# A change to a kernel

A Trainium2 kernel in raw Bass. Each change is traced through the code before it is run; then its result is given, and at the end why.

## The inputs

The reference program's inputs, by name, type and shape:

~~~text
x: float32 [4, 512, 256]
ctx_1024: float32 [4, 512, 256]
mask_SxS2_bk1: bool [512, 512]
L0_xattn_Wq: float32 [256, 256]
L0_xattn_bq: float32 [256]
L0_xattn_Wk: float32 [256, 256]
L0_xattn_bk: float32 [256]
L0_xattn_Wv: float32 [256, 256]
L0_xattn_bv: float32 [256]
L0_xattn_Wo: float32 [256, 256]
L0_xattn_bo: float32 [256]
L0_ffn_W1: float32 [8, 256, 1024]
L0_ffn_b1: float32 [8, 1024]
L0_ffn_W2: float32 [8, 1024, 256]
L0_ffn_b2: float32 [8, 256]
L0_ffn_Wr: float32 [256, 8]
L0_ffn_br: float32 [8]
L1_xattn_wq_w: float32 [256, 1024]
L1_xattn_wq_b: float32 [1024]
L1_xattn_wk_w: float32 [256, 1024]
L1_xattn_wk_b: float32 [1024]
L1_xattn_wv_w: float32 [256, 1024]
L1_xattn_wv_b: float32 [1024]
L1_xattn_mk: float32 [1, 128, 1024]
L1_xattn_mv: float32 [1, 128, 1024]
L1_xattn_wo_w: float32 [1024, 256]
L1_xattn_wo_b: float32 [256]
L1_ffn_qweights: int32 [6, 256, 256]
L1_ffn_scales: float32 [6, 256, 16]
L1_ffn_biases: float32 [6, 256]
L1_ffn_lora_a: float32 [6, 32, 256]
L1_ffn_lora_b: float32 [6, 256, 32]
L1_ffn_ln_gamma: float32 [3, 256]
L1_ffn_ln_beta: float32 [3, 256]
~~~

## The kernel

This version passes the check below. Parts that the changes do not touch are left out, as marked.

~~~python
from contextlib import ExitStack
import concourse.bass as bass
from concourse import mybir
F32 = mybir.dt.float32
F32R = mybir.dt.float32r
BF16 = mybir.dt.bfloat16
I32 = mybir.dt.int32
U32 = mybir.dt.uint32
U8 = mybir.dt.uint8
ALU = mybir.AluOpType
ACT = mybir.ActivationFunctionType
AX = mybir.AxisListType.X
P = 128
B, S, D = 4, 512, 256
NT = S // P
DC = D // P
N_TILES = B * NT
# ... lines 18 to 25 left out
H1, DK = 16, 64
MEM = P
PAIRS = H1 // 2
KT1 = NT + 1
# ... lines 30 to 40 stand in the diff
    def at(self, b, n):
        assert isinstance(b, int) or self.first * self.per + self.before + n > 0
        return b * self.per + (self.before + n)
    def wait(self, eng, b, n):
        at = self.at(b, n)
        if not isinstance(at, int) or at > 0:
            eng.wait_ge(self.sem, at)
    def wait_apart(self, eng, b, n, met, at):
        value = self.at(b, n)
        if not isinstance(value, int):
            value = eng.to_reg(value)
        eng.wait_ge(met, at)
        eng.wait_ge(self.sem, value)
def attention0(nc, x_all, A, held):
    with ExitStack() as ctx:
        def sb(name, shape, dt=F32):
            return ctx.enter_context(nc.sbuf_tensor("a0_" + name, shape, dt))
        def ps(name, shape, dt=F32):
            return ctx.enter_context(nc.psum_tensor("a0_" + name, shape, dt))
        def sem(name):
            return ctx.enter_context(nc.semaphore("a0_" + name))
        M_BANKS = 3
# ... lines 63 to 68 left out
        ident = sb("ident", [P, P])
# ... lines 70 to 90 left out
        probs = sb("probs", [P, 4, 2, S])
# ... lines 92 to 95 left out
        o_norm = sb("o_norm", [P, NG0, S])
        p_s = ps("p_s", [P, 2, 2, S])
        p_m = ps("p_m", [P, M_BANKS, S])
# ... lines 99 to 157 left out
        def _(sp):
# ... lines 159 to 171 left out
            def stack(b, half):
                at = 8 * (half % 2)
                for n, (stack, parts) in enumerate(halves):
                    split_ready.wait(sp, b, 2 * half + n + 1)
                    for k, part in enumerate(parts):
                        sp.dma_start(stack[DH0 * k:DH0 * (k + 1), at:at + G0, :].bitcast(F32),
                                     part[0:P // 2, n, :].bitcast(F32)).then_inc(stacked[0].sem, 16)
            def stack_last(half):
                at = 8 * (half % 2) + G0
                for n, (stack, parts) in enumerate(halves):
                    for k, part in enumerate(parts):
                        sp.dma_start(stack[DH0 * k:DH0 * (k + 1), at:at + G0, :].bitcast(F32),
                                     part[P // 2:P, n, :].bitcast(F32)).then_inc(stacked[1].sem, 16)
            def bring_maxima(b, g):
                nm_ready.wait(sp, b, g + 1)
                at = G0 * (g % NG0)
# ... lines 188 to 209 left out
        def _(pool):
# ... lines 211 to 226 left out
            def bias(b):
# ... lines 228 to 238 left out
        def _(act):
# ... lines 240 to 244 left out
            def project(b, half, n, m):
                split_ready.wait(act, b, 2 * half + n - 1)
                for count in stacked:
                    count.wait(act, b, 16 * 6 * half)
                at = half % 2
# ... lines 250 to 253 left out
            def exps(b, g, j):
# ... lines 255 to 257 left out
                act.activation(probs[:, j % 4, :, :], p_s[:, j % 2, :, :], ACT.Exp).then_inc(exp_done.sem, 1)
            def read_output(b, g):
                pv_done.wait(act, b, NT * (g + 1))
                act.activation(o_norm[:, g, :], p_o[:], ACT.Copy).then_inc(o_read.sem, 1)
# ... lines 262 to 291 left out
        def _(dve):
            bv_slots = bv[:].rearrange("p (h s) -> p h s", s=SLOT)
            def begin_norm(b):
# ... lines 295 to 303 left out
                dve.tensor_scalar(rstd[:], mean_var[:, :, 1], EPS, None, ALU.add).then_inc(stats_done.sem, 1)
# ... lines 305 to 317 left out
            def values(b, fill, i):
                m = fill.bank()
                m_full.wait(dve, b, fill.n)
                dve.tensor_tensor(v[:, 2 * i:2 * i + 2, :, 0:DH0], m.rearrange("p (t h d) -> p t h d", t=2, h=H0),
                                  bv_slots[:, :, 0:DH0].unsqueeze(1).broadcast_to([P, 2, H0, DH0]),
                                  ALU.add).then_inc(m_free.sem, 1)
            def split(b, half, n):
                hi_ready.wait(dve, b, 2 * half + n + 1)
                if n == 0:
                    for count in stacked:
                        count.wait(dve, b, 16 * 6 * half)
# ... lines 329 to 340 left out
            def normalize(b, fill, freed, g):
# ... lines 342 to 347 left out
                dve.tensor_tensor(o_norm[:, g, :], o_norm[:, g, :], recip[:], ALU.mult).then_inc(norm_ready.sem, 1)
# ... lines 349 to 420 left out
        def _(pe):
            class Banks(Fill):
# ... lines 423 to 425 left out
                def free(self, count=m_free, n=None):
                    if len(self.readers) >= M_BANKS:
                        before, at = self.readers[-M_BANKS]
                        before.wait(pe, self.b, at)
# ... lines 430 to 443 left out
            def project(b, banks, half, n):
# ... lines 445 to 451 left out
                at = P * (half % 2)
# ... lines 453 to 556 left out
            with pe.Fori(0, B - 1) as b:
                turn(b, True)
            turn(B - 1, False)
class Attention1Weights:
# ... lines 561 to 563 left out
    def __init__(self, nc, ctx):
        def sb(name, shape):
            return ctx.enter_context(nc.sbuf_tensor("a1_" + name, shape, F32))
        each, lins = DC * self.HD, NLIN * DC * D
        space = sb("space", [P, 3 * each])
        assert 3 * each == 2 * lins
# ... lines 570 to 577 left out
        self.stats = sb("row_stats", [P, N_TILES, 6])
        self.mean_var = sb("row_mean_var", [P, N_TILES, 2])
        self.rstd = sb("row_rstd", [P, N_TILES])
        self.ffn_in = ctx.enter_context(nc.semaphore("a1_ffn_in"))
        self.bqk = sb("bqk", [P, 2, PAIRS])
        self.loaded = ctx.enter_context(nc.semaphore("a1_weights_in"))
# ... lines 584 to 592 left out
def mixture_attention1(nc, x_all, A, held):
    with ExitStack() as ctx:
        def sb(name, shape, dt=F32):
            return ctx.enter_context(nc.sbuf_tensor("a1_" + name, shape, dt))
        def ps(name, shape, dt=F32):
            return ctx.enter_context(nc.psum_tensor("a1_" + name, shape, dt))
# ... lines 599 to 606 stand in the diff
        BRING, RANK = 3, 2
        QUERY_PARTS, KEY_PARTS = 3, 5
        assert PAIRS % HELD == 0
        wq, wk, wv, bv, bo, bqk = held.wq, held.wk, held.wv, held.bv, held.bo, held.bqk
        with ExitStack() as until_experts_end:
            w1, w2 = (until_experts_end.enter_context(nc.sbuf_tensor("a1_" + name, shape, F32))
                      for name, shape in (("w1", [P, RING, DC, FF]), ("w2", [P, RING, FC, D])))
# ... lines 614 to 617 left out
        probs = sb("probs", [P, KT1, 2, S])
        back = probs[:, 0:NT].rearrange("p k i (t d) -> p (k i t) d", d=D)
        xn_all = back
        o_norm = sb("o_norm", [P, PAIRS, S])
        e_xn_t = o_norm[:, 0:4].rearrange("p (u c) n -> p u c n", u=2)
        zeros = o_norm[:, 4:7].rearrange("p a n -> p (a n)")
        xn = o_norm[:, PAIRS - 2:PAIRS, :].rearrange("p a (t d) -> p (a t) d", d=D)
        v = sb("v", [P, 2, NT, 2 * P])
# ... lines 626 to 647 stand in the diff
        br = sb("br", [P, E])
        ident = sb("ident", [P, P])
        ones = sb("ones", [P, P])
        minus_half = sb("minus_half", [P, NT])
        e_stats, e_mean_var, e_rstd = held.stats, held.mean_var, held.rstd
        top = sb("top", [P, N_TILES])
        e_total = sb("e_total", [P, N_TILES])
        chosen = sb("chosen", [P, N_TILES])
        ends = sb("ends", [P, 2, 2 * E])
        first = sb("first", [P, E])
        slot_f = sb("slot_f", [P, N_TILES])
        owner_f = sb("owner_f", [P, TILES])
        b1 = sb("b1", [P, RING, FC])
# ... lines 661 to 673 left out
        neg_max = sb("neg_max", [2 * NT, P], F32R)
        recip = sb("recip", [P, S])
        p_s = ps("p_s", [P, 2, 2, S])
        M_BANKS = 3
# ... lines 678 to 702 stand in the diff
                 ("out", "score", "score", "maximum", "maximum", "maximum", "times_v", "value"),
                 ("out", "score", "score", "maximum", "maximum", "maximum", "times_v", "value"),
                 ("out", "score", "score", "maximum", "maximum", "times_v", "rows"),
                 ("out", "score", "maximum", "maximum", "total", "score", "turn", "times_v"))
        ROW_FILLS = 2
        PER_MAX = 2 * (NT + 1)
        def steps(p, kt, ahead, behind):
            for what in STEPS[kt]:
                if what == "value" and (p % 2 or p == PAIRS - 2 and not ahead):
                    continue
                if what == "rows" and (p != PAIRS - 4 or not ahead):
# ... lines 714 to 722 left out
        FILLS = {"query": 1, "key": 1, "maximum": 1, "turn": 1, "value": 1, "rows": ROW_FILLS, "out": 1, "total": 1}
        DVE_FILLS = {"maximum": 1, "value": 1, "rows": ROW_FILLS, "out": 1, "total": 1}
# ... lines 725 to 732 left out
        assert PER % M_BANKS == 0
# ... lines 734 to 756 left out
        OPENING = (("key", 0), ("values", 0), ("key", 1), ("values", 1), ("key", 2), ("rows", 0), ("query", 0), ("query", 1),
                   ("maxima", 0), ("query", 2), ("maxima", 1))
        OPENING_FILLS = {"values": 1, "rows": ROW_FILLS, "maxima": PER_MAX + 1}
# ... lines 760 to 765 left out
        class Fill:
            def __init__(self, start=0):
                self.n = start
            def bank(self):
                self.n += 1
                return p_m[:, (BASE + self.n - 1) % M_BANKS, :]
# ... lines 772 to 774 left out
        def _(sp):
            sp.dma_start(wr[:], A["L0_wr"]).then_inc(e_loaded, 16)
            sp.dma_start(br[:], A["L0_br"].partition_broadcast(P)).then_inc(e_loaded, 16)
            for dst, src in ((xn_t[:].rearrange("p c n -> p (c n)"), A["L1_mk"]), (mem_v[:], A["L1_mv"])):
# ... lines 779 to 807 stand in the diff
                                 (hi[0:P:2], hi[1:P:2], lo[0:P:2], lo[1:P:2])):
# ... lines 809 to 819 stand in the diff
                                 part[:, n, :].bitcast(F32)).then_inc(landed, 16)
            def stack_key(p, n, landed):
                s = 2 * (p % HELD)
                for dst, part in zip(key_halves(k_hl, lambda half, i: half[:, s + i, :]),
                                     (hi[0:P:2], hi[1:P:2], lo[0:P:2], lo[1:P:2])):
                    sp.dma_start(dst.bitcast(F32), part[:, n, :].bitcast(F32)).then_inc(landed, 16)
# ... lines 826 to 852 left out
                stack_key(p, KEY_AT[p], k_first[p])
            for p in range(BRING):
                split_ready.wait(sp, -1, 2 * PAIRS + BRING + p + 1)
# ... lines 856 to 862 stand in the diff
                turn(b, True)
            turn(B - 1, False)
        @block.gpsimd
        def _(pool):
            pool.memset(zeros[:], 0.0).then_inc(e_filled, 1)
            pool.memset(ident[:], 0.0)
# ... lines 869 to 875 left out
            pool.affine_select(out=ident[:], in_=ident[:], compare_op=ALU.not_equal, fill=1.0, base=0,
# ... lines 877 to 885 left out
            pool.iota(expert_id[:], pattern=[[0, N_TILES], [1, E]], base=-E, channel_multiplier=0,
                      allow_small_or_imprecise_dtypes=True)
            pool.iota(steps_of[:], pattern=[[0, E], [CT, STEPS_OF]], base=0, channel_multiplier=0,
                      allow_small_or_imprecise_dtypes=True)
            pool.iota(tile_id[:], pattern=[[1, TILES], [0, E]], base=0, channel_multiplier=0,
                      allow_small_or_imprecise_dtypes=True).then_inc(e_consts, 1)
            pool.wait_ge(cleared, 16 * ZERO_PARTS)
            pool.wait_ge(slots_ready, 1)
            for t in range(N_TILES):
                pool.indirect_dma_start(out=A["x_slots"], out_offset=bass.IndirectOffsetOnAxis(ap=slot[:, t:t + 1], axis=0),
# ... lines 896 to 906 stand in the diff
            def bias(b):
                xn_ready.wait(pool, b, 1 + 1)
                xb = x_all[:, bass.ds((b + 1) * NT, NT), :]
                pool.tensor_tensor(xb, xb, bo[:].unsqueeze(1).broadcast_to([P, NT, D]), ALU.add)\
                    .then_inc(biased.sem, 1)
            def add_tile(b, p, kt):
# ... lines 913 to 915 left out
                pool.tensor_tensor(probs[:, kt], probs[:, kt - 1], probs[:, kt], ALU.add)\
                    .then_inc(tile_added.sem, 1)
            def turn(b, ahead):
                for p in range(PAIRS):
                    if ahead and p == PAIRS - 5:
                        invert_deviation(b)
                    if not ahead and p == PAIRS - 1:
                        pool.wait_ge(f_stats_done, 3)
                        r = e_rstd[:, 0:N_TILES - NT].rearrange("p (u t) -> p u t", t=NT)
                        pool.tensor_tensor(r, r, minus_half[:].unsqueeze(1).broadcast_to([P, B - 1, NT]), ALU.pow)
                    for kt in range(1, KT1):
                        add_tile(b, p, kt)
# ... lines 928 to 934 stand in the diff
                pool.indirect_dma_start(out=back[:, t, :], out_offset=None, in_=A["y_slots"],
                                        in_offset=bass.IndirectOffsetOnAxis(ap=slot[:, t:t + 1], axis=0))\
                    .then_inc(gathered[t // NT], 16)
            bias(-1)
            turn(0, True)
            with pool.Fori(1, B - 1) as b:
# ... lines 941 to 943 left out
        def _(act):
            for u in range(B):
                act.wait_ge(e_turned_rows, u + 1)
                if u >= 2:
                    act.wait_ge(l_full, u - 1)
                for c in range(DC):
                    last = act.activation(e_xn_t[:, u % 2, c, :], p_h[:, 2 * (u % 2) + c, :], ACT.Copy)
# ... lines 951 to 968 stand in the diff
                if isinstance(b, int) and b == 0 and p == BRING:
                    for landed in q_first:
                        act.wait_ge(landed, 16 * QUERY_PARTS)
                    for landed in k_first:
                        act.wait_ge(landed, 16 * KEY_PARTS)
                act.activation(hi[:, n, :], m, ACT.Identity, bias=bqk[:, n, p % PAIRS:p % PAIRS + 1])\
                   .then_inc(hi_ready.sem, 1)
            def exps(b, p, kt, total):
# ... lines 977 to 981 left out
                act.activation(probs[:, kt, :, :], p_s[:, (KT1 * p + kt) % 2, :, :], ACT.Exp).then_inc(exp_done.sem, 1)
            def read_output(b, p):
                pv_done.wait(act, b, KT1 * (p + 1))
                norm_ready.wait(act, b, p - 1)
                act.activation(o_raw[:, p % 2, :], p_o[:], ACT.Copy).then_inc(o_read.sem, 1)
# ... lines 987 to 1010 left out
            def open_project(n, p, at, freed):
# ... lines 1012 to 1015 left out
                act.activation(hi[:, at, :], m, ACT.Identity, bias=bqk[:, n, p:p + 1]).then_inc(hi_ready.sem, 1)
# ... lines 1017 to 1033 left out
        def _(dve):
            def measure(u):
# ... lines 1036 to 1043 left out
                dve.tensor_scalar(e_rstd[:, NT * u:NT * (u + 1)], e_mean_var[:, NT * u:NT * (u + 1), 1], EPS, None,
                                  ALU.add).then_inc(e_stats_done, 1)
# ... lines 1046 to 1066 left out
            step(dve.tensor_tensor(logits[:], p_l[:], br[:].unsqueeze(1).broadcast_to([P, N_TILES, E]), ALU.add))
# ... lines 1068 to 1075 left out
            step(dve.tensor_reduce(e_total[:], e_exps[:], AX, ALU.add))
            dve.reciprocal(gate[:], e_total[:])
            dve.wait_ge(ranked, 1)
            step(dve.tensor_copy(upto[:, 0, N_TILES:, :], p_rank_sum.rearrange("p (t e) -> p t e", e=E)))
            for k in range(4):
                was, now = upto[:, k % 2], upto[:, (k + 1) % 2]
                step(dve.tensor_tensor(now[:, N_TILES:, :], was[:, N_TILES:, :],
                                       was[:, N_TILES - (1 << k):2 * N_TILES - (1 << k), :], ALU.add))
            counts = upto[:, 0, 2 * N_TILES - 1, :]
            step(dve.tensor_tensor(over[:], counts.unsqueeze(2).broadcast_to([P, E, STEPS_OF]), steps_of[:], ALU.is_gt))
            step(dve.tensor_reduce(ends[:, 0, E:], over[:], AX, ALU.add))
            for k in range(3):
                was, now = ends[:, k % 2], ends[:, (k + 1) % 2]
                step(dve.tensor_tensor(now[:, E:], was[:, E:], was[:, E - (1 << k):2 * E - (1 << k)], ALU.add))
            step(dve.tensor_scalar(first[:], ends[:, 1, E - 1:2 * E - 1], float(CT), None, ALU.mult))
            step(dve.tensor_tensor(place[:], upto[:, 0, N_TILES - 1:2 * N_TILES - 1, :],
                                   first[:].unsqueeze(1).broadcast_to([P, N_TILES, E]), ALU.add))
            step(dve.tensor_tensor(place[:], p_rank.rearrange("p (t e) -> p t e", e=E), place[:], ALU.add))
            step(dve.tensor_tensor(place[:], place[:], one_hot[:], ALU.mult))
            step(dve.tensor_reduce(slot_f[:], place[:], AX, ALU.add))
            dve.tensor_copy(slot[:], slot_f[:]).then_inc(slots_ready, 1)
            step(dve.tensor_tensor(past[:], tile_id[:], ends[:, 1, E:].unsqueeze(1).broadcast_to([P, TILES, E]),
                                   ALU.is_ge))
            step(dve.tensor_reduce(owner_f[:], past[:], AX, ALU.add))
            dve.tensor_scalar(owner[:], owner_f[:], float(E - 1), None, ALU.min).then_inc(owner_ready, 1)
            dve.wait_ge(held.loaded, held.LOADS)
            dve.wait_ge(loaded, 16 * 2)
            flat = lambda t: t[:].rearrange("p c n -> p (c n)")
            dve.tensor_scalar(bqk[:, 0, :], bqk[:, 0, :], DK ** -0.5, None, ALU.mult).then_inc(bqk_ready, 1)
            dve.tensor_scalar(wq[:], wq[:], DK ** -0.5, None, ALU.mult).then_inc(scaled, 1)
# ... lines 1106 to 1120 stand in the diff
                    dve.scalar_tensor_tensor(out=x_all[:, t, :], in0=back[:, t, :], scalar=gate[:, t:t + 1],
                                             in1=x_all[:, t, :], op0=ALU.mult, op1=ALU.add).then_inc(combined, 1)
            def begin_norm(b):
                xb = x_all[:, bass.ds((b + 1) * NT, NT), :]
# ... lines 1125 to 1132 left out
                dve.tensor_scalar(rstd[:], mean_var[:, :, 1], EPS, None, ALU.add).then_inc(stats_done.sem, 1)
            def end_norm(b):
                xb = x_all[:, bass.ds((b + 1) * NT, NT), :]
# ... lines 1136 to 1147 left out
            def values(b, fill, group, half):
# ... lines 1149 to 1151 left out
                dve.tensor_tensor(v[:, group % 2, 2 * half:2 * half + 2, :], m.rearrange("p (t d) -> p t d", t=2),
                                  cols.unsqueeze(1).broadcast_to([P, 2, 2 * P]), ALU.add).then_inc(m_free.sem, 1)
# ... lines 1154 to 1185 left out
            def normalize(b, p, m, n, freed):
# ... lines 1187 to 1191 left out
                dve.tensor_tensor(o_norm[:, p % PAIRS, :], o_raw[:, p % 2, :], recip[:], ALU.mult).then_inc(norm_ready.sem, 1)
            def add_output(b, fill, t, back):
# ... lines 1194 to 1198 left out
                dve.tensor_tensor(xb[:, t, :], xb[:, t, :], m[:, 0:D], ALU.add).then_inc(m_free.sem, 1)
            def measure_ahead(b):
# ... lines 1201 to 1209 left out
                dve.tensor_scalar(e_rstd[:, 0:N_TILES - NT], e_mean_var[:, 0:N_TILES - NT, 1], EPS, None,
                                  ALU.add).then_inc(f_stats_done, 1)
# ... lines 1212 to 1220 left out
            def add_lora(b, fill, lin):
# ... lines 1222 to 1225 left out
                dve.tensor_tensor(w, w, m.rearrange("p (c d) -> p c d", c=DC), ALU.add).then_inc(m_free.sem, 1)
# ... lines 1227 to 1286 left out
            for what, p in OPENING:
# ... lines 1288 to 1297 left out
                elif what == "query":
# ... lines 1299 to 1301 left out
                    elif p == 1:
                        combine(2)
                        combine(3)
                        dve.wait_ge(combined, N_TILES)
# ... lines 1306 to 1311 left out
            with dve.Fori(1, B - 1) as b:
# ... lines 1313 to 1315 left out
        def _(pe):
            def turn_tokens(u):
# ... lines 1318 to 1320 left out
                for t in range(NT):
                    for c in range(DC):
                        mm = pe.transpose(p_h[:, 2 * (u % 2) + c, P * t:P * (t + 1)],
                                          xn_all[:, NT * u + t, P * c:P * (c + 1)], ident[:])
# ... lines 1325 to 1337 left out
                    turn_tokens(u + 1)
                score_rows(u)
            pe.wait_ge(hot_ready, 1)
            hot = one_hot[:].rearrange("p t e -> p (t e)")
# ... lines 1342 to 1375 stand in the diff
                    self.b, self.freed, self.readers = b, freed, list(readers)
                def free(self, count=m_free, n=None):
                    if len(self.readers) >= M_BANKS:
                        before, at = self.readers[-M_BANKS]
                        before.wait(pe, self.b, at)
# ... lines 1381 to 1387 left out
            def turn_rows(b, banks):
                xn_ready.wait(pe, b, 1 + 1)
                each = NT // ROW_FILLS
                for i in range(ROW_FILLS):
                    m = banks.free()
                    for c in range(DC):
                        for k in range(each):
                            mm = pe.transpose(m[:, (c * each + k) * P:(c * each + k + 1) * P],
                                              xn[:, each * i + k, c * P:(c + 1) * P], ident[:])
                    done(mm)
            def project(b, banks, p, n):
# ... lines 1399 to 1405 left out
                at = P * (p % PAIRS)
                for c in range(DC):
                    mm = pe.matmul(m, w[:, c, at:at + P], src[:, c, :], start=(c == 0), stop=(c == DC - 1))
                done(mm)
            def values(b, banks, group, half):
                m = banks.free()
                at = 2 * P * (group % 4)
                for i in range(2):
                    t = 2 * half + i
# ... lines 1415 to 1418 left out
            def maximum(b, banks, p, i, first=None):
                head, t = i % 2, i // 2
                s = 2 * (p % HELD) + head
                rows = slice(DK * head, DK * (head + 1))
# ... lines 1423 to 1485 left out
            def lora(banks, lin):
                m = banks.free()
                rows = slice(LR * (lin // 2), LR * (lin // 2 + 1))
# ... lines 1489 to 1584 left out
def feed_forward1(nc, x_all, A, held):
    with ExitStack() as ctx:
        def sb(name, shape, dt=F32):
            return ctx.enter_context(nc.sbuf_tensor("f1_" + name, shape, dt))
        def ps(name, shape, dt=F32):
            return ctx.enter_context(nc.psum_tensor("f1_" + name, shape, dt))
        def sem(name):
            return ctx.enter_context(nc.semaphore("f1_" + name))
        BLOCKS = NLIN // 2
        w = held.scale
        bias = sb("bias", [P, NLIN, D])
        gamma, beta = sb("gamma", [P, BLOCKS, DC]), sb("beta", [P, BLOCKS, DC])
        ident = sb("ident", [P, P])
# ... lines 1598 to 1604 left out
        p_t = ps("p_t", [P, 2, DC, S])
        p_y = ps("p_y", [P, 2, NT, D])
# ... lines 1607 to 1614 left out
        cleared, consts, loaded = sem("cleared"), sem("consts"), sem("loaded")
        stats_done, rstd_ready = sem("stats_done"), sem("rstd_ready")
        h_ready, y_ready = sem("h_ready"), sem("y_ready")
# ... lines 1618 to 1623 left out
        def _(sp):
            sp.dma_start(bias[:].rearrange("p l d -> p (l d)"), A["f1_bias"].partition_broadcast(P)).then_inc(loaded, 16)
# ... lines 1626 to 1633 left out
        def _(pool):
            pool.memset(ident[:], 0.0)
            pool.memset(minus_half[:], -0.5).then_inc(cleared, 1)
            pool.wait_ge(cleared, 1)
# ... lines 1638 to 1642 left out
            def add_bias(blk, u):
                pool.wait_ge(t_full, step_at(blk, 0, u) + 1)
                pool.tensor_tensor(h[:, u], h[:, u], bias[:, 2 * blk + 1, :].unsqueeze(1).broadcast_to([P, NT, D]),
                                   ALU.add).then_inc(biased, 1)
            invert_deviation(-1, B - 1)
            pool.wait_ge(loaded, LOADS)
            for blk, u in RUNS:
                add_bias(blk, u)
                invert_deviation(blk, u)
                if blk == BLOCKS - 1:
                    pool.wait_ge(biased, B * blk + u + 1)
                    xu = x_all[:, u * NT:(u + 1) * NT, :]
                    pool.tensor_tensor(xu, xu, h[:, u], ALU.add).then_inc(joined, 1)
        @block.scalar
        def _(act):
            act.wait_ge(loaded, LOADS)
            for k, (blk, second, u) in enumerate(STEPS):
                act.wait_ge(t_full, k + 1)
                for c in range(DC):
                    if second:
                        last = act.activation(y_t[:, u, c, :], p_t[:, k % 2, c, :], ACT.Gelu,
                                              bias=beta[:, blk, c:c + 1], scale=gamma[:, blk, c:c + 1])
# ... lines 1665 to 1668 left out
        def _(dve):
            def measure(blk, u, src):
# ... lines 1671 to 1679 left out
                dve.tensor_scalar(rstd[:, u, :], mean_var[:, u, :, 1], EPS, None, ALU.add).then_inc(stats_done, 1)
# ... lines 1681 to 1694 left out
            def begin(k, blk, u):
                dve.wait_ge(lin_full, k + 1)
                dve.tensor_tensor(y[:, u], p_y[:, k % 2], bias[:, 2 * blk, :].unsqueeze(1).broadcast_to([P, NT, D]),
                                  ALU.add).then_inc(lin_read, 1)
                dve.wait_ge(lin_read, k + 1)
                measure(blk, u, y[:, u])
            def end(k, blk, u):
# ... lines 1702 to 1708 left out
                dve.tensor_tensor(into, p_y[:, k % 2], into, ALU.add).then_inc(lin_read, 1)
# ... lines 1710 to 1716 left out
        def _(pe):
            pe.wait_ge(consts, 1)
            def turn(k):
                blk, second, u = STEPS[k]
                src = (h, y)[second]
                if second:
                    pe.wait_ge(y_ready, B * blk + u + 1)
                elif blk == 0:
                    pe.wait_ge(h_ready, u + 1)
# ... lines 1726 to 1756 left out
def lay_out(inputs):
    import numpy as np
    a = {k: np.asarray(v) for k, v in inputs.items()}
    def rows(w):
# ... lines 1761 to 1765 left out
    turned = lambda w: w.reshape(-1, 4, 4, DH0).transpose(0, 1, 3, 2).reshape(-1, D)
# ... lines 1767 to 1812 left out
    A = {k: nc.dram_tensor("in_" + k, v.shape, U8 if v.dtype == bool else mybir.dt.from_np(v.dtype),
                              kind="ExternalInput").ap()
         for k, v in arrays.items()}
    A["out"] = nc.dram_tensor("out", [B, S, D], F32, kind="ExternalOutput").ap()
    for name in ("x_slots", "y_slots"):
        A[name] = nc.dram_tensor(name, [TILES * CT, D], F32, kind="Internal").ap()
# ... lines 1819 to 1827 left out
~~~

## The check

Each version is built for the chip and then run in the instruction-level simulator with its race detector on. The run must end, and the outputs must be finite and agree with the reference within bounds. A version can fail by a data race, a semaphore race, a deadlock, NaN or inf, wrong values, a read of memory that it has not written, or a refusal by the build. The simulator fills memory that was never written with NaN and refuses most reads of bytes that still belong to an earlier tile. The race detector takes semaphore waits and drains, with what follows from them, as order. Queue order serves between TensorE's matmuls and transposes, except in the row-tile case below; on another engine it does not order a compute instruction's write after an earlier compute instruction's read, whatever the distance. It also counts as data races, when nothing orders them, two engines on one PSUM bank and 32-partition quadrant, reads included; two matmuls from different row tiles of one tiling mode into one bank and quadrant; and two Pool instructions in which different Q7 cores both read or both write the same 16 partitions, the cores being counted from each operand's start partition. A wait on an engine's compute instruction covers its earlier compute instructions. Most reads of SBUF or PSUM bytes last written under another tensor's name are refused, padding included.

## Change 1, to the kernel above

~~~diff
--- before.py
+++ after.py
@@ -30,11 +30,9 @@
 NLIN, LR, GROUP = 6, 32, 16
 E, FF = 8, 1024
 FC = FF // P
-CT = 256
-TT = CT // P
+CT = P
 TILES = B * S // CT + E - 1
 RING = 3
-assert TILES % RING == 0
 class Count:
     def __init__(self, sem, per, before=0, first=0):
         self.sem, self.per, self.before, self.first = sem, per, before, first
@@ -599,8 +597,9 @@
         def sem(name):
             return ctx.enter_context(nc.semaphore("a1_" + name))
         STEPS_OF = B * S // CT
-        TURNS = TILES // RING
-        ZERO_PARTS = 5
+        HALVES = FF // S
+        ZERO_ROWS = 6 * P
+        ZERO_PARTS = -(-TILES * CT // ZERO_ROWS)
         HD = H1 * DK
         ROWS = DK + 1
         HELD = 4
@@ -626,22 +625,22 @@
         scrap = sb("o_raw", [P, 2, S])
         o_raw = scrap
         v_rows = v[:].rearrange("p g t d -> p (g t d)")
-        e_rows = v_rows[:, 0:RING * TT * D].rearrange("p (r t d) -> p r t d", r=RING, t=TT)
-        rows_t = o_raw[:].rearrange("p a (c n) -> p a c n", c=DC)
+        e_rows = v_rows[:, 0:RING * D].rearrange("p (r d) -> p r d", r=RING)
+        rows_t = o_raw[:, :, 0:DC * CT].rearrange("p a (c n) -> p a c n", c=DC)
         small = o_raw[:].rearrange("p a n -> p (a n)")
         before = small[:, 0:P]
         expert_id, one_hot, logits, shifted, e_exps = (
             small[:, P * i:P * (i + 1)].rearrange("p (t e) -> p t e", e=E) for i in range(1, 6))
-        tile_id, past = (small[:, P * i:P * i + TILES * E].rearrange("p (t e) -> p t e", e=E) for i in range(6, 8))
-        hidden = probs[:, NT].rearrange("p i (c n) -> p (i c) n", n=CT)
+        tile_id, past = (small[:, P * i:P * i + TILES * E].rearrange("p (t e) -> p t e", e=E) for i in (6, 3))
+        h_rows = o_norm[:, 0:4].rearrange("p (b a) n -> p b (a n)", b=2)
+        hidden = o_norm[:, 4:8].rearrange("p (b a) (c n) -> p b (a c) n", b=2, n=CT)
         small_2 = probs[:, NT].rearrange("p i n -> p (i n)")
         upto = small_2[:, 0:4 * N_TILES * E].rearrange("p (k t e) -> p k t e", k=2, e=E)
         place = small_2[:, 4 * N_TILES * E:5 * N_TILES * E].rearrange("p (t e) -> p t e", e=E)
         over, steps_of = (small_2[:, at:at + E * STEPS_OF].rearrange("p (e k) -> p e k", e=E)
                           for at in (5 * N_TILES * E, 5 * N_TILES * E + E * STEPS_OF))
-        yb = sb("yb", [P, RING * (TT + 1) * D])
-        y = yb[:, 0:RING * TT * D].rearrange("p (r t d) -> p r t d", r=RING, t=TT)
-        b2 = yb[:, RING * TT * D:RING * (TT + 1) * D].rearrange("p (r d) -> p r d", r=RING)
+        yb = sb("yb", [P, PAIRS * D])
+        y, b2 = (yb[:, RING * D * i:RING * D * (i + 1)].rearrange("p (r d) -> p r d", r=RING) for i in range(2))
         wo = yb[:, 0:PAIRS * D].rearrange("p (a d) -> p a d", d=D)
         slot, gate, owner = sb("slot", [P, N_TILES], U32), sb("gate", [P, N_TILES]), sb("owner", [P, TILES], I32)
         wr = sb("wr", [P, DC, E])
@@ -678,25 +677,21 @@
         p_mo = ps("p_mo", [P, M_BANKS + 1, S])
         p_m, p_o = p_mo[:, 0:M_BANKS, :], p_mo[:, M_BANKS, :]
         p_h = p_s[:].rearrange("p a i n -> p (a i) n")
-        p_y = p_mo[:, M_BANKS - 1:M_BANKS + 1, :]
-        p_t = p_m[:, 0, :].rearrange("p (c n) -> p c n", c=DC)
+        p_y = p_mo[:, 3, 0:D]
+        p_t = p_mo[:, 0, 0:DC * CT].rearrange("p (c n) -> p c n", c=DC)
+        p_ht = p_mo[:, 1:3, :].rearrange("p a (c n) -> p (a c) n", n=CT)
         p_l = p_m[:, 1, 0:N_TILES * E].rearrange("p (t e) -> p t e", e=E)
-        p_rank, p_rank_sum = p_y[:, 0, 0:N_TILES * E], p_y[:, 1, 0:N_TILES * E]
+        p_rank, p_rank_sum = p_mo[:, 2, 0:N_TILES * E], p_mo[:, 3, 0:N_TILES * E]
         cleared, e_filled, e_consts, e_loaded = sem("cleared"), sem("e_filled"), sem("e_consts"), sem("e_loaded")
         e_stats_done, e_rstd_ready, e_xn_ready = sem("e_stats_done"), sem("e_rstd_ready"), sem("e_xn_ready")
         e_turned_rows, copied, l_full = sem("e_turned_rows"), sem("copied"), sem("l_full")
         shifted_ready, exps_ready, hot_ready = sem("shifted_ready"), sem("exps_ready"), sem("hot_ready")
         ranked, step_done = sem("ranked"), sem("step_done")
         slots_ready, owner_ready, scattered = sem("slots_ready"), sem("owner_ready"), sem("scattered")
-        rows_in = [Count(sem(f"rows_in{r}"), 16) for r in range(RING)]
-        w_in = [Count(sem(f"w_in{r}"), 64) for r in range(RING)]
-        turned = Count(sem("turned"), RING)
-        rows_t_ready = Count(sem("rows_t_ready"), RING)
-        h_full = Count(sem("h_full"), RING * FC)
-        h_ready = Count(sem("h_ready"), RING * FC)
-        h_used = Count(sem("h_used"), RING * FC)
-        y_ready = Count(sem("y_ready"), RING)
-        y_stored = Count(sem("y_stored"), 16 * RING)
+        rows_in, w1_in, w2_in = ([sem(f"{k}_in{r}") for r in range(RING)] for k in ("rows", "w1", "w2"))
+        turned, rows_t_ready = sem("turned"), sem("rows_t_ready")
+        h_full, h_copied, ht_full = sem("h_full"), sem("h_copied"), sem("ht_full")
+        h_ready, h_used, y_ready, y_stored = sem("h_ready"), sem("h_used"), sem("y_ready"), sem("y_stored")
         gathered = [sem(f"gathered{u}") for u in range(B)]
         combined = sem("combined")
         STEPS = (("query", "score", "score", "key", "times_v"),
@@ -779,29 +774,34 @@
                 sp.dma_start(dst, src).then_inc(loaded, 16)
             sp.dma_start(ctx_t[:], A["ctx_t"][0]).then_inc(ctx_in.sem, 16)
             sp.wait_ge(e_filled, 1)
-            part = TILES * CT // ZERO_PARTS
-            for i in range(ZERO_PARTS):
-                sp.dma_start(A["x_slots"][i * part:(i + 1) * part, :].rearrange("(p r) d -> p (r d)", p=P),
-                             zeros[:]).then_inc(cleared, 16)
-            def load_weights(i, r):
-                e = sp.value_load(owner[0:1, bass.ds(i * RING + r, 1)], min_val=0, max_val=E - 1)
+            for at in range(0, TILES * CT, ZERO_ROWS):
+                n = min(ZERO_ROWS, TILES * CT - at)
+                sp.dma_start(A["x_slots"][at:at + n, :].rearrange("(p r) d -> p (r d)", p=P),
+                             zeros[:, 0:n // P * D]).then_inc(cleared, 16)
+            def load_first(n):
+                r = n % RING
+                e = sp.value_load(owner[0:1, n:n + 1], min_val=0, max_val=E - 1)
                 sp.dma_start(w1[:, r, :, :], A["L0_w1"][bass.ds(e, 1)].rearrange("o p c f -> p (o c) f"))\
-                  .then_inc(w_in[r].sem, 16)
+                  .then_inc(w1_in[r], 16)
+            def load_second(n):
+                r = n % RING
+                e = sp.value_load(owner[0:1, n:n + 1], min_val=0, max_val=E - 1)
                 sp.dma_start(b1[:, r, :], A["L0_b1"][bass.ds(e, 1)].rearrange("o p c -> p (o c)"))\
-                  .then_inc(w_in[r].sem, 16)
+                  .then_inc(w2_in[r], 16)
                 sp.dma_start(b2[:, r, :], A["L0_b2"][bass.ds(e, 1)].rearrange("o p d -> p (o d)"))\
-                  .then_inc(w_in[r].sem, 16)
+                  .then_inc(w2_in[r], 16)
                 sp.dma_start(w2[:, r, :, :], A["L0_w2"][bass.ds(e, 1)].rearrange("o p c d -> p (o c) d"))\
-                  .then_inc(w_in[r].sem, 16)
-            def load_rows(i, r):
-                sp.dma_start(e_rows[:, r, :, :], A["x_slots"][bass.ds((i * RING + r) * CT, CT), :]
-                             .rearrange("(t p) d -> p t d", p=P)).then_inc(rows_in[r].sem, 16)
+                  .then_inc(w2_in[r], 16)
+            def load_rows(n):
+                sp.dma_start(e_rows[:, n % RING, :], A["x_slots"][n * CT:(n + 1) * CT, :])\
+                  .then_inc(rows_in[n % RING], 16)
             sp.wait_ge(owner_ready, 1)
-            for r in range(RING):
-                load_weights(0, r)
+            for n in range(RING):
+                load_first(n)
+                load_second(n)
             sp.wait_ge(scattered, 16 * N_TILES)
-            for r in range(RING):
-                load_rows(0, r)
+            for n in range(RING):
+                load_rows(n)
             sp.wait_ge(prep, 3)
             sp.wait_ge(filled_s, 1)
             for dst, part in zip(key_halves(mem_hl, lambda half, i: half[:, i].rearrange("p a n -> p (a n)")),
@@ -809,11 +809,13 @@
                 sp.dma_start(dst.bitcast(F32), part.rearrange("p a n -> p (a n)").bitcast(F32)).then_inc(mem_in, 16)
             sp.dma_start(mem_h1[0:DK].rearrange("p i a n -> p i (a n)").bitcast(F32),
                          hi[:].rearrange("p a n -> p (a n)").bitcast(F32)).then_inc(mem_in, 16)
-            with sp.Fori(0, TURNS - 1) as i:
-                for r in range(RING):
-                    y_ready.wait(sp, i, r + 1)
-                    load_rows(i + 1, r)
-                    load_weights(i + 1, r)
+            for n in range(TILES - RING):
+                sp.wait_ge(turned, n + 1)
+                load_rows(n + RING)
+                sp.wait_ge(h_full, HALVES * (n + 1))
+                load_first(n + RING)
+                sp.wait_ge(y_ready, n + 1)
+                load_second(n + RING)
             def stack_query(p, n, landed):
                 for dst, part in ((q_hh[0:DK], hi), (q_hh[DK:P], hi), (q_lm[0:DK], lo)):
                     sp.dma_start(dst[:, 2 * (p % HELD):2 * (p % HELD) + 2, :].bitcast(F32),
@@ -856,7 +858,7 @@
                 stack_query(p, QUERY_AT[p], q_first[p])
                 if p:
                     bring_maxima(-1, PAIRS + p - 1)
-            sp.wait_ge(y_stored.sem, 16 * TILES)
+            sp.wait_ge(y_stored, 16 * TILES)
             sp.dma_start(wo, A["L1_wo"]).then_inc(wo_in, 16)
             turn(0, True)
             with sp.Fori(1, B - 1) as b:
@@ -896,11 +898,9 @@
                                         in_=xn_all[:, t, :], in_offset=None).then_inc(scattered, 16)
             pool.wait_ge(scattered, 16 * N_TILES)
             pool.memset(k_h1[:].bitcast(F32), 1.0).then_inc(filled_s, 1)
-            with pool.Fori(0, TURNS) as i:
-                for r in range(RING):
-                    y_ready.wait(pool, i, r + 1)
-                    pool.dma_start(A["y_slots"][bass.ds((i * RING + r) * CT, CT), :]
-                                   .rearrange("(t p) d -> p t d", p=P), y[:, r, :, :]).then_inc(y_stored.sem, 16)
+            for n in range(TILES):
+                pool.wait_ge(y_ready, n + 1)
+                pool.dma_start(A["y_slots"][n * CT:(n + 1) * CT, :], y[:, n % RING, :]).then_inc(y_stored, 16)
             def invert_deviation(b):
                 stats_done.wait(pool, b, 3 + 3)
                 pool.tensor_tensor(rstd[:], rstd[:], minus_half[:], ALU.pow).then_inc(rstd_ready.sem, 1)
@@ -928,7 +928,7 @@
                     if ahead and p == PAIRS - 2:
                         bias(b)
             pool.wait_ge(held.loaded, held.LOADS)
-            pool.wait_ge(y_stored.sem, 16 * TILES)
+            pool.wait_ge(y_stored, 16 * TILES)
             for t in range(N_TILES):
                 if t == 2 * NT:
                     invert_deviation(-1)
@@ -951,18 +951,14 @@
                 last.then_inc(copied, 1)
             act.wait_ge(shifted_ready, 1)
             act.activation(e_exps[:], shifted[:], ACT.Exp).then_inc(exps_ready, 1)
-            with act.Fori(0, TURNS) as i:
-                for r in range(RING):
-                    for c in range(FC):
-                        n = FC * r + c
-                        h_full.wait(act, i, n + 1)
-                        if c == 0:
-                            w_in[r].wait(act, i, 64)
-                        if n >= 4:
-                            h_used.wait(act, i, n - 3)
-                        act.activation(hidden[:, c % 4, :], p_h[:, c % 4, 0:CT], ACT.Gelu, bias=b1[:, r, c:c + 1])\
-                           .then_inc(h_ready.sem, 1)
-                h_used.wait(act, i, RING * FC)
+            for n in range(TILES):
+                for c in range(FC):
+                    act.wait_ge(ht_full, FC * n + c + 1)
+                    if c == 0:
+                        act.wait_ge(w2_in[n % RING], 48 * (n // RING + 1))
+                    act.activation(hidden[:, n % 2, c, :], p_ht[:, c, :], ACT.Gelu, bias=b1[:, n % RING, c:c + 1])\
+                       .then_inc(h_ready, 1)
+            act.wait_ge(h_used, TILES)
             def project(b, p, n, m):
                 split_ready.wait(act, b, 2 * p + n - 1)
                 stacked.wait(act, b, 16 * (QUERY_PARTS + KEY_PARTS) * p)
@@ -1106,15 +1102,28 @@
             dve.tensor_copy(flat(hi), flat(xn_t)).then_inc(prep, 1)
             dve.wait_ge(prep, 1)
             dve.tensor_tensor(flat(lo), flat(xn_t), flat(hi).bitcast(F32), ALU.subtract).then_inc(prep, 2)
-            with dve.Fori(0, TURNS) as i:
-                for r in range(RING):
-                    turned.wait(dve, i, r + 1)
-                    dve.tensor_copy(rows_t[:, r % 2, :, :], p_t[:]).then_inc(rows_t_ready.sem, 1)
-                    h_used.wait(dve, i, FC * (r + 1))
-                    if r:
-                        y_stored.wait(dve, i, 16 * r)
-                    dve.tensor_tensor(y[:, r, :, :], p_y[:, :, 0:D], b2[:, r, :].unsqueeze(1).broadcast_to([P, TT, D]),
-                                      ALU.add).then_inc(y_ready.sem, 1)
+            def copy_rows(n):
+                dve.wait_ge(turned, n + 1)
+                dve.tensor_copy(rows_t[:, n % 2, :, :], p_t[:]).then_inc(rows_t_ready, 1)
+            def copy_hidden(n):
+                for half in range(HALVES):
+                    dve.wait_ge(h_full, HALVES * n + half + 1)
+                    dve.tensor_copy(h_rows[:, n % 2, S * half:S * (half + 1)], p_h[:, HALVES * (n % 2) + half, :])\
+                       .then_inc(h_copied, 1)
+            def add_bias(n):
+                dve.wait_ge(h_used, n + 1)
+                if n:
+                    dve.wait_ge(y_stored, 16 * n)
+                dve.tensor_tensor(y[:, n % RING, :], p_y, b2[:, n % RING, :], ALU.add).then_inc(y_ready, 1)
+            copy_rows(0)
+            copy_rows(1)
+            copy_hidden(0)
+            for n in range(TILES):
+                if n + 1 < TILES:
+                    copy_hidden(n + 1)
+                if n + 2 < TILES:
+                    copy_rows(n + 2)
+                add_bias(n)
             def combine(u):
                 dve.wait_ge(gathered[u], 16 * NT)
                 for t in range(NT * u, NT * (u + 1)):
@@ -1342,34 +1351,50 @@
             pe.matmul(p_rank, before[:], hot, start=True, stop=True)
             pe.matmul(p_rank_sum, ones[:], hot, start=True, stop=True).then_inc(ranked, 1)
             pe.wait_ge(slots_ready, 1)
-            with pe.Fori(0, TURNS) as i:
-                for r in range(RING):
-                    rows_in[r].wait(pe, i, 16)
-                    for t in range(TT):
-                        for c in range(DC):
-                            mm = pe.transpose(p_t[:, c, P * t:P * (t + 1)], e_rows[:, r, t, P * c:P * (c + 1)], ident[:])
-                    mm.then_inc(turned.sem, 1)
-                    w_in[r].wait(pe, i, 64)
-                    rows_t_ready.wait(pe, i, r + 1)
-                    for c in range(FC + 2):
-                        if c < FC:
-                            n = FC * r + c
-                            if n >= 4:
-                                h_ready.wait(pe, i, n - 3)
-                            for k in range(DC):
-                                mm = pe.matmul(p_h[:, c % 4, 0:CT], w1[:, r, k, P * c:P * (c + 1)],
-                                               rows_t[:, r % 2, k, :], start=(k == 0), stop=(k == DC - 1))
-                            mm.then_inc(h_full.sem, 1)
-                        if c >= 2:
-                            d = c - 2
-                            h_ready.wait(pe, i, FC * r + d + 1)
-                            if d == 0 and r:
-                                y_ready.wait(pe, i, r)
-                            for t in range(TT):
-                                mm = pe.matmul(p_y[:, t, 0:D], hidden[:, d % 4, P * t:P * (t + 1)], w2[:, r, d, :],
-                                               start=(d == 0), stop=(d == FC - 1))
-                            mm.then_inc(h_used.sem, 1)
-                y_ready.wait(pe, i, RING)
+            def turn_rows_in(n):
+                pe.wait_ge(rows_in[n % RING], 16 * (n // RING + 1))
+                if n:
+                    pe.wait_ge(rows_t_ready, n)
+                for c in range(DC):
+                    mm = pe.transpose(p_t[:, c, :], e_rows[:, n % RING, P * c:P * (c + 1)], ident[:])
+                mm.then_inc(turned, 1)
+            def first_product(n):
+                pe.wait_ge(w1_in[n % RING], 16 * (n // RING + 1))
+                pe.wait_ge(rows_t_ready, n + 1)
+                if n >= 2:
+                    pe.wait_ge(h_copied, HALVES * (n - 1))
+                for half in range(HALVES):
+                    for k in range(DC):
+                        mm = pe.matmul(p_h[:, HALVES * (n % 2) + half, :], rows_t[:, n % 2, k, :],
+                                       w1[:, n % RING, k, S * half:S * (half + 1)], start=(k == 0), stop=(k == DC - 1))
+                    mm.then_inc(h_full, 1)
+            def turn_hidden(n):
+                if n:
+                    pe.wait_ge(h_ready, FC * n)
+                for c in range(FC):
+                    if c % (FC // HALVES) == 0:
+                        pe.wait_ge(h_copied, HALVES * n + c // (FC // HALVES) + 1)
+                    pe.transpose(p_ht[:, c, :], h_rows[:, n % 2, P * c:P * (c + 1)], ident[:]).then_inc(ht_full, 1)
+            def second_product(n):
+                pe.wait_ge(w2_in[n % RING], 48 * (n // RING + 1))
+                if n:
+                    pe.wait_ge(y_ready, n)
+                for d in range(FC):
+                    pe.wait_ge(h_ready, FC * n + d + 1)
+                    mm = pe.matmul(p_y, hidden[:, n % 2, d, :], w2[:, n % RING, d, :],
+                                   start=(d == 0), stop=(d == FC - 1))
+                mm.then_inc(h_used, 1)
+            turn_rows_in(0)
+            turn_rows_in(1)
+            first_product(0)
+            for n in range(TILES):
+                turn_hidden(n)
+                if n + 1 < TILES:
+                    first_product(n + 1)
+                if n + 2 < TILES:
+                    turn_rows_in(n + 2)
+                second_product(n)
+            pe.wait_ge(y_ready, TILES)
             class Banks(Fill):
                 def __init__(self, b, start=0, freed=0, readers=()):
                     super().__init__(start)
~~~

### Trace

1. Hunks, in order.
- Constants: `CT` 256 → 128, `TT` and the ring assert go; `TILES` = 2048/128 + 7 = 23.
- `STEPS_OF` = 16, `HALVES` = 2, `ZERO_ROWS` = 768, `ZERO_PARTS` = ceil(2944/768) = 4.
- SBUF views: `e_rows` [P,3,256]; `rows_t` = first 256 columns of each `o_raw` row; `tile_id` at 768, `past` at 384 of `small`; `h_rows` in `o_norm[:, 0:4]`, `hidden` in `o_norm[:, 4:8]`; `yb` 2304 → 2048 floats.
- PSUM in `p_mo`: `p_t` bank 0, `p_ht` banks 1 and 2, `p_y` bank 3; plain semaphores, new `w1_in`, `w2_in`, `h_copied`, `ht_full`.
- SP: zero fill in 4 parts; loads split into `load_first`, `load_second`, `load_rows`; unrolled refill loop; renamed `y_stored` wait.
- Pool: unrolled stores of `y`; renamed wait.
- ACT: Gelu from `p_ht[:, c, :]` into `hidden`.
- DVE: `copy_rows`, `copy_hidden`, `add_bias`.
- PE: `turn_rows_in`, `first_product`, `turn_hidden`, `second_product`.

2. Bounds and space. `tile_id` covers 768..952 of 1024 (23 × 8 = 184). `over` covers 640..768 and `steps_of` 768..896 of `small_2`'s 1024. `y` is 0..768 and `b2` 768..1536 of `yb`'s 2048; `wo` is 8 × 256 = 2048. PSUM allocation is unchanged and SBUF shrinks. `zeros` holds 3 × 512 = 1536 floats; parts of 768, 768, 768 and 640 rows need 1536, 1536, 1536 and 1280. Four DMAs give 64 = `16 * ZERO_PARTS`. Everything fits.

3. Aliases. Does `past` (384..568) overwrite live data? It covers `logits` (384..512) and part of `shifted` (512..640). DVE writes it after the stepped `tensor_reduce(e_total[:], e_exps[:], ...)`, whose input is ACT's Exp of `shifted`. The wait on `exps_ready` lies in lines left out.
`hidden` covers `zeros`, which the zero DMAs read. The chain is `pool.wait_ge(cleared, ...)`, scatter, `sp.wait_ge(scattered, ...)`, `rows_in`, PE, `ht_full`, ACT, so the first Gelu write follows those reads.
`h_rows` covers `e_xn_t`, read by `score_rows` on PE; `copy_hidden(0)` waits on `h_full`, raised by a later PE instruction, and that covers the earlier ones.
`rows_t` covers `small` 0..256 and 512..768; `copy_rows(0)` waits `turned >= 1`, which follows `pe.wait_ge(slots_ready, 1)`, past the readers of `before`, `expert_id` and `e_exps`. All views are under the name of the tensor that is written.

4. Shapes and values. `first_product`: stationary `rows_t[:, n % 2, k, :]` is [128 d, 128 tokens], moving `w1[..., S*half:S*(half+1)]` is [128 d, 512]; the output [128 tokens, 512] fp32 is one whole bank of `p_h`. `turn_hidden` turns each 128-column piece to [128 f, 128 tokens], so `b1[:, r, c:c + 1]` is again a per-partition bias. `second_product` sums 8 pieces into `p_y` [128, 256] with `start=(d == 0)`. PSUM is read only by DVE and ACT, one PSUM input each. The arithmetic matches the old one. How the builder handles 46 unrolled `value_load` calls is not in the printed lines, and the Trainium skill does not say.

5. DMA semaphores. `rows_in[r]` and `w1_in[r]` carry one DMA per use: tile 0 waits 16, tile 3 waits 32, tile 22 waits 16 × 8 = 128. `load_rows(n + 3)` waits `turned >= n + 1`; `load_first(n + 3)` waits `h_full >= 2(n + 1)`. Both follow PE's wait and last read of the slot. `w2_in[r]` takes three DMAs, waited at the full 48 per use; `load_second(n + 3)` waits `y_ready >= n + 1`, which follows `h_used`, hence PE's reads of `w2`, ACT's eight Gelus through `h_ready`, and DVE's read of `b2`. For `y_stored`, `add_bias(n)` waits 16n before raising `y_ready` to n + 1, so a single store is in flight. No wait can be met by mixed increments.

6. Progress. PE trip n needs rows n + 2, issued in SP trip n − 1 after `y_ready >= n − 1` and `turned >= n`; both are reached by earlier trips. `first_product(n + 1)` needs SP trip n − 2. `second_product(n)` needs `y_ready >= n` from `add_bias(n − 1)`; before it DVE needs `h_full` of tile n and `turned >= n + 2`, both issued in PE trip n − 1. Final counts: `h_used` 23, `y_ready` 23, `y_stored` 368. No cycle appears.

7. Reuse between tiles.
- `p_t`: `pe.wait_ge(rows_t_ready, n)` orders the transposes of tile n after the copy of tile n − 1.
- `p_h`: tile n uses banks 2(n % 2) and 2(n % 2) + 1; `h_copied >= 2(n − 1)` covers tile n − 2 (n = 2: 2; n = 22: 42). DVE reads half 0 while PE fills half 1, a different bank.
- `rows_t`, `h_rows`, `hidden`: each rewrite waits on `turned`, `h_full` or `ht_full` from a PE instruction later than the reader of two tiles before.
- `p_y`: `pe.wait_ge(y_ready, n)`.
- `p_ht` across tiles: `pe.wait_ge(h_ready, FC * n)` covers all Gelus of tile n − 1. First use of banks 1 and 2 follows `slots_ready`, past DVE's reads of `p_l` and `p_rank`.
Each of these is closed by its quoted wait.

8. `p_ht` inside one tile. `p_mo[:, 1:3, :].rearrange("p a (c n) -> p (a c) n", n=CT)` puts pieces c = 0..3 in bank 1 (512 bytes each) and c = 4..7 in bank 2, all on 128 partitions. PE runs `pe.transpose(p_ht[:, c, :], ...).then_inc(ht_full, 1)` for each c. ACT runs `act.wait_ge(ht_full, FC * n + c + 1)` and then reads `p_ht[:, c, :]`.
Is ACT's read of piece 0 ordered with PE's write of piece 1? Tile 0: ACT waits `ht_full >= 1`, met by transpose 0 alone. Transposes 1, 2, 3 write bank 1 as well. PE's only waits in that loop are `h_copied >= 1` at c = 0 and `h_copied >= 2` at c = 4, both raised by DVE, which waits on no Gelu. ACT's extra wait on `w2_in[0] >= 48` is a DMA count from loads issued before any transpose. So neither access is ordered before the other. The same holds for reads of pieces 1, 2 against later writes in bank 1, and of 4, 5, 6 in bank 2, in every tile up to 22. The old code gave each piece its own bank, `p_h[:, c % 4, 0:CT]`. The Trainium skill, in "PSUM — Partial Sum Buffer", states that two engines on one bank and quadrant collide even when they touch disjoint columns, and the check counts this as a data race. The fault is present from tile 0.

9. Weighing. Bounds, values, semaphore counts and progress hold on the printed lines. The unordered pair of step 8, ACT's Gelu read of `p_ht[:, 0, :]` and PE's transpose into `p_ht[:, 1, :]` in bank 1 of `p_mo`, depends on no schedule, since no semaphore chain links the two. No earlier fault follows from the printed code. The forecast is a data race, reported as a PSUM bank conflict in the first expert tile.

Verdict before the run: it fails with a data race (chance of passing: 4 in 100).

### Result

The version failed with a data race.

~~~text
PsumBankConflict: PSUM bank conflict (core 0): Activation READ(a1_p_mo) and the earlier PE WRITE(a1_p_mo) both use PSUM bank 5, partitions 0-31, and nothing orders them: the earlier instruction is PE instruction #1294 and engine Activation is only synchronized with PE instructions through #1291.
Prior Instruction I-7813 :  PE Matmult out=[dt.float32@a1_p_mo_set+896:[[2048, 128], [1, 128]]] in=[dt.float32@a1_ident_set:[[128, 128], [1, 128]], dt.float32@a1_o_norm_set+384:[[4096, 128], [1, 128]]] start_tensor_calc=True stop_tensor_calc=True is_transpose=True tile_size=(128, 128) tile_position=(0, 0)  update:S[a1_ht_full]++1
Current Instruction I-4583 : ACT Activation wait:S[a1_w2_in0]>=48 out=[dt.float32@a1_o_norm_set+2048:[[4096, 128], [1, 128]]] in=[dt.float32@a1_p_mo_set+512:[[2048, 128], [1, 128]], dt.float32@a1_b1_set:[[24, 128], [1, 1]], 1, 0] func=ActivationFunctionType.Gelu  update:S[a1_h_ready]++1
~~~

## Trying a fix

Step 8 found it: PE #1294 writes piece 3 (`p_mo` offset 896) while ACT reads piece 0 (offset 512), synchronized only through #1291. ACT needs a count covering all four transposes of the bank; waiting there keeps the per-piece layout and PE's increments unchanged.

~~~diff
--- before.py
+++ after.py
@@ -954,5 +954,5 @@
             for n in range(TILES):
                 for c in range(FC):
-                    act.wait_ge(ht_full, FC * n + c + 1)
+                    act.wait_ge(ht_full, FC * n + FC // HALVES * (c // (FC // HALVES) + 1))
                     if c == 0:
                         act.wait_ge(w2_in[n % RING], 48 * (n // RING + 1))
~~~

ACT now waits for 8n + 4 before pieces 0 to 3 and 8n + 8 before pieces 4 to 7, so PE has left a bank before ACT reads it. The existing `h_ready` wait orders the next tile's writes. No cycle arises: the eight transposes need only DVE's copies and the previous tile's Gelus. Space and final counts stay the same. What remains is a later fault in the new aliases or in left-out lines that the first message hid. Chance of passing: 84 in 100.

The patched version passed the check.

The pass confirms that the count per bank orders ACT's reads after PE's writes and that no second fault shows in the simulator; the patched version was not run on a chip. The patch cures the fault. It gives up ACT's reading of a bank that PE is still filling, which was the race itself; PE may still fill bank 2 while ACT reads bank 1. Raising `ht_full` only at the last transpose of each bank, with ACT's counts changed to match, would give the same order.

## Why change 1 failed

The rule comes from the check: two engines on one PSUM bank and quadrant need an order, reads included. The Trainium skill, "PSUM — Partial Sum Buffer", states that on trn2 such overlap raises a collision error even at disjoint columns, and that colliding reads mostly return wrong data, so on a chip the kernel can end with that error and wrong values when the accesses overlap (not run). Before the change, `p_h[:, c % 4, 0:CT]` put four successive pieces in four banks, and `h_ready.wait(pe, i, n - 3)` made PE wait for the Gelu read of a bank before writing it again.

The trace in hindsight. Step 8 decided it, and its finding holds; only its remark that the old code gave each piece its own bank is inexact, since pieces c and c + 4 shared one in turn. The message pairs the read of piece 0 with the write of piece 3 rather than piece 1, which step 9 named; step 8 had listed transposes 1, 2 and 3.

Step 3 rested on left-out lines for the `exps_ready` wait that protects `past`. Step 4's doubt about the unrolled `value_load` calls is settled for the build and the simulator: the patched version keeps both the `past` placement and the loads, and passed.

Step 3 left out that `rows_t[:, 1]` (512..768) also covers `past` at 512..568, which DVE reads after `slots_ready`. That pair is ordered through `sp.wait_ge(owner_ready, 1)`, `rows_in` and `turned`.

To carry over. When a change packs several matmul or transpose outputs into one PSUM bank, check that each read by another engine is ordered against every write into the same bank and quadrant, not only against the write of its own columns. Either the reader waits for the last of those writes, or the writer waits for the read before it writes there again; a per-piece count alone suffices only when no other unordered write goes to that bank and quadrant.
